# A change to a kernel

A Trainium2 kernel in raw Bass. Each change is traced through the code before it is run; then its result is given, and at the end why.

## The inputs

From the reference program:

~~~python
kernel_name = 'mk_dlrm_tower_d1_rec_r8_e80de9'
~~~

The reference program's inputs, by name, type and shape:

~~~text
dense_ctx: float32 [1024, 16]
ids: int32 [1024, 32]
tbl_0: float32 [125000, 64]
tbl_1: float32 [125000, 64]
tbl_2: float32 [1000, 64]
tbl_3: float32 [1000, 64]
tbl_4: float32 [1250, 64]
tbl_5: float32 [125000, 64]
tbl_6: float32 [12500, 64]
tbl_7: float32 [1250, 64]
tbl_8: float32 [1250, 64]
tbl_9: float32 [1000, 64]
tbl_10: float32 [12500, 64]
tbl_11: float32 [1250, 64]
tbl_12: float32 [1250, 64]
tbl_13: float32 [1000, 64]
tbl_14: float32 [1000, 64]
tbl_15: float32 [1000, 64]
tbl_16: float32 [1250, 64]
tbl_17: float32 [12500, 64]
tbl_18: float32 [1000, 64]
tbl_19: float32 [1250, 64]
tbl_20: float32 [12500, 64]
tbl_21: float32 [1000, 64]
tbl_22: float32 [12500, 64]
tbl_23: float32 [1000, 64]
tbl_24: float32 [1250, 64]
tbl_25: float32 [1000, 64]
tbl_26: float32 [1000, 64]
tbl_27: float32 [12500, 64]
tbl_28: float32 [1000, 64]
tbl_29: float32 [1250, 64]
tbl_30: float32 [1000, 64]
tbl_31: float32 [1000, 64]
W_top1: float32 [544, 512]
b_top1: float32 [512]
W_top2: float32 [512, 256]
b_top2: float32 [256]
W_top3: float32 [256, 1]
L0_rec_kernels: float32 [496, 64, 64]
~~~

## The kernel

This version passes the check below.

~~~python
import concourse.bass as bass
from concourse import mybir
from contextlib import ExitStack
PART = 128
B = 1024
F = 32
D = 64
NF = F // 2
DENSE = 16
H1, H2 = 512, 256
HB = 512
HALVES = B // HB
BT = HB // PART
GROUP = 4
ROWS = 32
PER_Z = GROUP * (ROWS // 2)
DENSE_ROW = 8
def tile_order():
    order = []
    for i in range(F - 2, -1, -1):
        ms = list(range((i + 1) // 2, NF))
        order += [(i, m) for m in (ms if i % 2 else ms[::-1])]
    return order
TILES = tile_order()
UNITS = len(TILES) // 2
for _u in range(UNITS):
    if TILES[2 * _u][1] > TILES[2 * _u + 1][1]:
        TILES[2 * _u], TILES[2 * _u + 1] = TILES[2 * _u + 1], TILES[2 * _u]
Z_TILES = len(TILES) // PER_Z + 1
K_COLS = len(TILES) * PART
K_CHUNK = 1024
K_CHUNKS = K_COLS // K_CHUNK
TILES_A_CHUNK = K_CHUNK // PART
def z_row(t):
    g = t // GROUP
    return t // PER_Z, ROWS * (t % GROUP) + 2 * (g % (ROWS // 2))
def build(nc, ids, tables, kmat, dense_t, w1, b1, w2, b2, w3, out):
    fp32, fp32r, i32 = mybir.dt.float32, mybir.dt.float32r, mybir.dt.int32
    ALU, ACT = mybir.AluOpType, mybir.ActivationFunctionType
    T_SLOTS = 3
    P_SLOTS = 4
    X_SLOTS = 8
    XA_SLOTS = 2
    PAIR_ROWS = 2 * D
    N1, N2 = H1 // PART, H2 // PART
    z_dram = nc.dram_tensor("z_scratch", (Z_TILES, PART, B), fp32, kind="Internal").ap()
    with ExitStack() as ctx:
        def sb(name, shape, dt=fp32):
            return ctx.enter_context(nc.sbuf_tensor(name, shape, dt))
        def sem(name):
            return ctx.enter_context(nc.semaphore(name))
        k_split = sb("k_split", [PART, K_COLS], fp32r)
        x2 = sb("x2", [PART, NF, HB])
        prod = sb("prod", [PART, P_SLOTS, 2 * HB])
        x_high = sb("x_high", [PART, XA_SLOTS, HB], fp32r)
        x_low = sb("x_low", [PART, XA_SLOTS, HB], fp32r)
        x_nat = sb("x_nat", [PART, X_SLOTS, BT, PAIR_ROWS])
        x_dup = sb("x_dup", [PART, BT, 2, D])
        z_out = sb("z_out", [PART, HB])
        ids_all = sb("ids_all", [PART, HALVES * BT * F], i32)
        ids_now = sb("ids_now", [PART, BT * F], i32)
        ident = sb("ident", [PART, PART])
        SEL0 = ROWS - 2
        select = sb("select", [PART, SEL0 + ROWS])
        b1_sb = sb("b1_sb", [PART, N1])
        b2_sb = sb("b2_sb", [PART, N2])
        w3_sb = sb("w3_sb", [PART, N2])
        t_ps = ctx.enter_context(nc.psum_tensor("t_ps", [PART, T_SLOTS, 2 * HB], fp32))
        z_ps = ctx.enter_context(nc.psum_tensor("z_ps", [PART, HB], fp32))
        xt_ps = ctx.enter_context(nc.psum_tensor("xt_ps", [PART, HB], fp32))
        w_flat = x_nat[:, :, :, :].rearrange("p s b c -> p (s b c)")
        w1_sb = w_flat[:, 0:Z_TILES * H1].rearrange("p (k n) -> p k n", n=H1)
        w2_sb = w_flat[:, Z_TILES * H1:Z_TILES * H1 + N1 * H2].rearrange("p (k n) -> p k n", n=H2)
        x2_flat = x2[:, :, :].rearrange("p m b -> p (m b)")
        z_sb = x2_flat[:, 0:Z_TILES * B].rearrange("p (k b) -> p k b", b=B)
        p_flat = prod[:, :, :].rearrange("p s b -> p (s b)")
        x2_left = x2_flat[:, Z_TILES * B:]
        h1_sb = [f[:, 0:N1 * HB].rearrange("p (n b) -> p n b", b=HB) for f in (p_flat, x2_left)]
        y_sb = p_flat[0:1, (N1 + N2) * HB:(N1 + N2) * HB + B]
        h2_sb = [f[:, N1 * HB:(N1 + N2) * HB].rearrange("p (n b) -> p n b", b=HB) for f in (p_flat, x2_left)]
        s_small = sem("small_loaded")
        s_kraw = [sem(f"k_raw_loaded{n}") for n in range(P_SLOTS)]
        s_khigh = sem("k_high_ready")
        s_klow = sem("k_low_ready")
        s_const = sem("constants_ready")
        s_ids = sem("ids_now_ready")
        s_pairs = sem("pool_went_on")
        s_gather = [[sem(f"gathered{n}_{r}") for r in range(2)] for n in range(X_SLOTS)]
        s_dup = sem("x_dup_ready")
        s_xt = sem("x_transposed")
        s_x2 = sem("x2_ready")
        s_xlow = sem("x_low_ready")
        s_main = sem("t_ready")
        s_prod = sem("prod_ready")
        s_sum = sem("sums_done")
        s_xsum = sem("x_sums_done")
        s_zout = sem("z_out_ready")
        s_zstore = sem("z_stored")
        s_zfree = sem("z_out_free")
        s_weights = sem("weights_loaded")
        s_zload = sem("z_loaded")
        s_layer = sem("layer_outputs_in_psum")
        s_act = sem("layer_outputs_in_sbuf")
        s_out = sem("out_stored")
        DUP_CREDIT = 2 * X_SLOTS
        XT_CREDIT = 1
        PROD_CREDIT = T_SLOTS
        SUM_CREDIT = P_SLOTS // 2
        XSUM_CREDIT = 1
        ZOUT_CREDIT = 2
        ZFREE_CREDIT = 1
        SUMS = len(TILES) // GROUP
        SUMS_A_Z = PER_Z // GROUP
        SPLITS = F - 1
        LAST_Z = Z_TILES - 1
        units_until = {i: max(n for n, (j, _) in enumerate(TILES) if j == i) // 2 + 1 for i in range(F - 1)}
        first_unit = {i: min(n for n, (j, _) in enumerate(TILES) if j == i) // 2 for i in range(F - 1)}
        plan = []
        prepped, summed = F, 0
        for u in range(UNITS):
            i_now = min(TILES[2 * u][0], TILES[2 * u + 1][0])
            own = [n for n, (i, _) in enumerate(TILES) if i == i_now]
            while prepped > i_now:
                prepped -= 1
                plan.append(("feature", prepped))
            plan.append(("unit", u))
            if i_now > 0 and prepped == i_now and 2 * u + 1 >= own[len(own) // 2]:
                prepped -= 1
                plan.append(("feature", prepped))
            if u % 2 == 0 and u >= 2:
                plan.append(("sum", summed))
                summed += 1
            if u == UNITS - 5:
                plan.append(("embedding sums", 0))
        while summed < SUMS:
            plan.append(("sum", summed))
            summed += 1
        z_order = []
        for what, n in plan:
            if what == "sum" and n % SUMS_A_Z == SUMS_A_Z - 1:
                z_order.append(n // SUMS_A_Z)
            elif what == "embedding sums":
                z_order.append(LAST_Z)
        LAYERS = [(1, hb, n) for hb in range(HALVES) for n in range(N1)]
        LAYERS += [(2, hb, n) for hb in range(HALVES) for n in range(N2)]
        LAYERS += [(3, hb, 0) for hb in range(HALVES)]
        BANKS = 2 * T_SLOTS
        def bank(q):
            return t_ps[:, q % BANKS // 2, q % 2 * HB:q % 2 * HB + HB]
        block = ctx.enter_context(nc.Block())
        @block.sync
        def _(sp):
            sp.dma_start(ids_all[:, :], ids).then_inc(s_small, 16)
            for slot in range(P_SLOTS):
                for half in range(2):
                    sp.dma_start(prod[D * half:D * half + D, slot, :], kmat[slot]).then_inc(s_kraw[slot], 16)
            sp.dma_start(b1_sb[:, :], b1).then_inc(s_small, 16)
            sp.dma_start(b2_sb[:, :], b2).then_inc(s_small, 16)
            sp.dma_start(w3_sb[:, :], w3).then_inc(s_small, 16)
            with sp.Fori(1, K_CHUNKS // P_SLOTS) as r:
                for slot in range(P_SLOTS):
                    sp.wait_ge(s_klow, r * P_SLOTS + (slot + 1 - P_SLOTS))
                    src = kmat[bass.ds(r * P_SLOTS + slot, 1)].rearrange("c p n -> (c p) n")
                    for half in range(2):
                        sp.dma_start(prod[D * half:D * half + D, slot, :], src).then_inc(s_kraw[slot], 16)
            with sp.Fori(0, HALVES) as h:
                for n, zt in enumerate(z_order):
                    sp.wait_ge(s_zout, h * Z_TILES + (n + 1 + ZOUT_CREDIT))
                    sp.dma_start(z_dram[zt][:, bass.ds(h * HB, HB)], z_out[:, :]).then_inc(s_zstore, 16)
                    sp.wait_ge(s_zstore, h * (16 * Z_TILES) + 16 * (n + 1))
                    sp.sem_inc(s_zfree, 1)
            sp.wait_ge(s_dup, HALVES * F + DUP_CREDIT)
            sp.dma_start(w1_sb, w1).then_inc(s_weights, 16)
            sp.dma_start(w2_sb, w2).then_inc(s_weights, 16)
            sp.wait_ge(s_prod, HALVES * UNITS + PROD_CREDIT)
            sp.wait_ge(s_xsum, HALVES + XSUM_CREDIT)
            for zt in range(LAST_Z):
                sp.dma_start(z_sb[:, zt, :], z_dram[zt]).then_inc(s_zload, 16)
            lo, hi = DENSE_ROW, DENSE_ROW + DENSE
            sp.dma_start(z_sb[0:lo, LAST_Z, :], z_dram[LAST_Z][0:lo, :]).then_inc(s_zload, 16)
            sp.dma_start(z_sb[lo:hi, LAST_Z, :], dense_t).then_inc(s_zload, 16)
            sp.dma_start(z_sb[hi:PART, LAST_Z, :], z_dram[LAST_Z][hi:PART, :]).then_inc(s_zload, 16)
            sp.wait_ge(s_act, len(LAYERS))
            sp.dma_start(out, y_sb[:, :]).then_inc(s_out, 16)
            sp.wait_ge(s_out, 16)
        @block.gpsimd
        def _(pool):
            nc.gpsimd.memset(ident[:, :], 0.0).then_inc(s_const, 1)
            nc.gpsimd.memset(select[:, :], 0.0).then_inc(s_const, 1)
            pool.wait_ge(s_small, 64)
            nc.gpsimd.tensor_copy(ids_now[:, :], ids_all[:, 0:BT * F]).then_inc(s_ids, 1)
            pool.wait_ge(s_const, 2)
            nc.gpsimd.affine_select(out=ident[:, :], in_=ident[:, :], compare_op=ALU.not_equal, fill=1.0,
                                    base=0, pattern=[[-1, PART]], channel_multiplier=1).then_inc(s_const, 1)
            pool.wait_ge(s_const, 3)
            nc.gpsimd.memset(select[0:D, SEL0:SEL0 + 1], 1.0).then_inc(s_const, 1)
            pool.wait_ge(s_const, 4)
            nc.gpsimd.memset(select[D:PART, SEL0 + 1:SEL0 + 2], 1.0).then_inc(s_const, 1)
            pool.sem_inc(s_dup, DUP_CREDIT)
            pool.sem_inc(s_xt, XT_CREDIT)
            pool.sem_inc(s_prod, PROD_CREDIT)
            pool.sem_inc(s_sum, SUM_CREDIT)
            pool.sem_inc(s_xsum, XSUM_CREDIT)
            pool.sem_inc(s_zout, ZOUT_CREDIT)
            pool.sem_inc(s_zfree, ZFREE_CREDIT)
            with pool.Fori(0, HALVES) as h:
                pool.wait_ge(s_ids, h + 1)
                pool.sem_inc(s_pairs, 1)
                for n in range(NF):
                    m, slot = NF - 1 - n, n % X_SLOTS
                    pool.wait_ge(s_dup, h * F + 2 * (n + 1))
                    pool.sem_inc(s_pairs, 1)
                    for r in (1, 0):
                        f = 2 * m + r
                        for bt in range(BT):
                            nc.gpsimd.indirect_dma_start(
                                x_nat[:, slot, bt, D * r:D * r + D], None, tables[f],
                                bass.IndirectOffsetOnAxis(ap=ids_now[:, bt * F + f:bt * F + f + 1], axis=0),
                            ).then_inc(s_gather[slot][r], 16)
                for slot in range(X_SLOTS):
                    for r in range(2):
                        pool.wait_ge(s_gather[slot][r], (h + 1) * (16 * BT * NF // X_SLOTS))
                        pool.sem_inc(s_pairs, 1)
                nc.gpsimd.tensor_copy(ids_now[:, :], ids_all[:, bass.ds((HALVES - 1 - h) * (BT * F), BT * F)])\
                    .then_inc(s_ids, 1)
        @block.scalar
        def _(act):
            with act.Fori(0, K_CHUNKS // P_SLOTS) as r:
                for slot in range(P_SLOTS):
                    act.wait_ge(s_kraw[slot], (r + 1) * 32)
                    nc.scalar.activation(k_split[:, bass.ds((r * P_SLOTS + slot) * K_CHUNK, K_CHUNK)],
                                         prod[:, slot, :], ACT.Copy).then_inc(s_khigh, 1)
            with act.Fori(0, HALVES) as h:
                def feature(i):
                    m, slot = i // 2, (NF - 1 - i // 2) % X_SLOTS
                    act.wait_ge(s_gather[slot][i % 2],
                                h * (16 * BT * NF // X_SLOTS) + 16 * BT * ((NF - 1 - m) // X_SLOTS + 1))
                    act.wait_ge(s_xt, h * F + (F - 1 - i + XT_CREDIT))
                    rows = x_nat[:, slot, :, D * (i % 2):D * (i % 2) + D]
                    nc.scalar.activation(x_dup[:, :, :, :], rows.unsqueeze(2).broadcast_to([PART, BT, 2, D]),
                                         ACT.Copy).then_inc(s_dup, 1)
                    if i < F - 1:
                        if i + 2 < F - 1:
                            act.wait_ge(s_main, h * UNITS + units_until[i + 2])
                        act.wait_ge(s_xt, h * F + (F - i + XT_CREDIT))
                        nc.scalar.activation(x_high[:, i % XA_SLOTS, :], xt_ps[:, :], ACT.Copy)
                    else:
                        act.wait_ge(s_prod, h * UNITS + PROD_CREDIT)
                        act.wait_ge(s_xsum, h + XSUM_CREDIT)
                        act.wait_ge(s_xt, h * F + (F - i + XT_CREDIT))
                    rows = slice(D * (i % 2), D * (i % 2) + D)
                    nc.scalar.activation(x2[rows, i // 2, :], xt_ps[rows, :], ACT.Copy).then_inc(s_x2, 1)
                def z_tile(n, src):
                    act.wait_ge(s_zfree, h * Z_TILES + (n + ZFREE_CREDIT))
                    nc.scalar.activation(z_out[:, :], src[:, :], ACT.Copy).then_inc(s_zout, 1)
                n = 0
                for what, k in plan:
                    if what == "feature":
                        feature(k)
                    elif what == "sum" and k % SUMS_A_Z == SUMS_A_Z - 1:
                        act.wait_ge(s_sum, h * SUMS + (k + 1 + SUM_CREDIT))
                        z_tile(n, z_ps)
                        n += 1
                    elif what == "embedding sums":
                        act.wait_ge(s_xsum, h + (1 + XSUM_CREDIT))
                        z_tile(n, xt_ps)
                        n += 1
            act.wait_ge(s_small, 64)
            for q, (layer, hb, n) in enumerate(LAYERS):
                act.wait_ge(s_layer, q + 1)
                if layer == 1:
                    nc.scalar.activation(h1_sb[hb][:, n, :], bank(q), ACT.Relu, bias=b1_sb[:, n:n + 1]).then_inc(s_act, 1)
                elif layer == 2:
                    nc.scalar.activation(h2_sb[hb][:, n, :], bank(q), ACT.Relu, bias=b2_sb[:, n:n + 1]).then_inc(s_act, 1)
                else:
                    nc.scalar.activation(y_sb[0:1, hb * HB:hb * HB + HB], bank(q)[0:1, :], ACT.Copy).then_inc(s_act, 1)
        @block.vector
        def _(dve):
            with dve.Fori(0, K_CHUNKS // P_SLOTS) as r:
                for slot in range(P_SLOTS):
                    dve.wait_ge(s_khigh, r * P_SLOTS + (slot + 1))
                    low = k_split[D:PART, bass.ds((r * P_SLOTS + slot) * K_CHUNK, K_CHUNK)]
                    nc.vector.tensor_tensor(low, prod[D:PART, slot, :], low.bitcast(fp32), ALU.subtract).then_inc(s_klow, 1)
            with dve.Fori(0, HALVES) as h:
                waiting = []
                def low_part():
                    i = waiting.pop(0)
                    dve.wait_ge(s_x2, h * F + (F - i))
                    nc.vector.tensor_tensor(x_low[:, i % XA_SLOTS, :], xt_ps[:, :],
                                            x_high[:, i % XA_SLOTS, :].bitcast(fp32), ALU.subtract).then_inc(s_xlow, 1)
                for what, k in plan:
                    if what == "feature" and k < F - 1:
                        if waiting:
                            low_part()
                        waiting.append(k)
                    if what != "unit":
                        continue
                    (ia, ma), (ib, mb) = TILES[2 * k], TILES[2 * k + 1]
                    if waiting and waiting[0] >= min(ia, ib):
                        low_part()
                    dve.wait_ge(s_main, h * UNITS + (k + 1))
                    if k == first_unit[min(ia, ib)]:
                        dve.wait_ge(s_x2, h * F + (F - min(ia, ib)))
                    if k % 2 == 0:
                        dve.wait_ge(s_sum, h * SUMS + (k // 2 + 1))
                    if ma == mb:
                        xj = x2[:, ma:ma + 1, :].broadcast_to([PART, 2, HB])
                    else:
                        xj = x2[:, ma:mb + 1, :]
                    view = lambda t: t.rearrange("p (t b) -> p t b", b=HB)
                    nc.vector.tensor_tensor(view(prod[:, k % P_SLOTS, :]), view(t_ps[:, k % T_SLOTS, :]), xj,
                                            ALU.mult).then_inc(s_prod, 1)
                    if waiting:
                        low_part()
        @block.tensor
        def _(pe):
            pe.wait_ge(s_const, 5)
            with pe.Fori(0, HALVES) as h:
                def feature(i):
                    pe.wait_ge(s_dup, h * F + (F - i + DUP_CREDIT))
                    if i == F - 1:
                        pe.wait_ge(s_zout, h * Z_TILES + 1)
                    else:
                        pe.wait_ge(s_x2, h * F + (F - 1 - i))
                        if i < F - 2:
                            pe.wait_ge(s_xlow, h * SPLITS + (F - 2 - i))
                    for bt in range(BT):
                        last = nc.tensor.transpose(xt_ps[:, bt * PART:bt * PART + PART],
                                                   x_dup[:, bt, :, :].rearrange("p r d -> p (r d)"), ident[:, :])
                    last.then_inc(s_xt, 1)
                def unit(u):
                    pe.wait_ge(s_prod, h * UNITS + max(u + 1, PROD_CREDIT))
                    for t in (2 * u, 2 * u + 1):
                        i, m = TILES[t]
                        if u == first_unit[i]:
                            pe.wait_ge(s_xlow, h * SPLITS + (F - 1 - i))
                        if t % TILES_A_CHUNK == 0:
                            pe.wait_ge(s_klow, t // TILES_A_CHUNK + 1)
                        dst = t_ps[:, u % T_SLOTS, t % 2 * HB:t % 2 * HB + HB]
                        weights = k_split[:, t * PART:t * PART + PART]
                        nc.tensor.matmul(dst, weights, x_high[:, i % XA_SLOTS, :], start=True, stop=False)
                        last = nc.tensor.matmul(dst, weights, x_low[:, i % XA_SLOTS, :], start=False, stop=True)
                    last.then_inc(s_main, 1)
                def selector(k):
                    return select[:, SEL0 - 2 * k:SEL0 - 2 * k + ROWS]
                def sum_round(g):
                    pe.wait_ge(s_prod, h * UNITS + (2 * g + 2 + PROD_CREDIT))
                    k = g % SUMS_A_Z
                    if g == 0:
                        pe.wait_ge(s_zout, h * Z_TILES + ZOUT_CREDIT)
                    elif k == 0:
                        pe.wait_ge(s_zout, h * Z_TILES + (z_order.index(g // SUMS_A_Z - 1) + 1 + ZOUT_CREDIT))
                    for c in range(GROUP):
                        u = 2 * g + c // 2
                        last = nc.tensor.matmul(z_ps[ROWS * c:ROWS * c + ROWS, :], selector(k),
                                                prod[:, u % P_SLOTS, c % 2 * HB:c % 2 * HB + HB],
                                                start=(k == 0), stop=(k == SUMS_A_Z - 1))
                    last.then_inc(s_sum, 1)
                def embedding_sums():
                    pe.wait_ge(s_x2, h * F + F)
                    pe.wait_ge(s_xlow, h * SPLITS + SPLITS)
                    for m in range(NF):
                        k, c = m // GROUP, m % GROUP
                        last = nc.tensor.matmul(xt_ps[ROWS * c:ROWS * c + ROWS, :], selector(k), x2[:, m, :],
                                                start=(k == 0), stop=(k == NF // GROUP - 1))
                    last.then_inc(s_xsum, 1)
                steps = {"feature": feature, "unit": unit, "sum": sum_round, "embedding sums": lambda _: embedding_sums()}
                for what, k in plan:
                    steps[what](k)
            pe.wait_ge(s_weights, 32)
            pe.wait_ge(s_zload, 16 * (Z_TILES + 2))
            pe.wait_ge(s_prod, HALVES * UNITS + PROD_CREDIT)
            need = {2: N1, 3: N2}
            for q, (layer, hb, n) in enumerate(LAYERS):
                ready = q - BANKS + 1
                if layer > 1:
                    ready = max(ready, 1 + max(p for p, (la, b, _) in enumerate(LAYERS) if (la, b) == (layer - 1, hb)))
                if ready > 0:
                    pe.wait_ge(s_act, ready)
                lots, rows = {1: (Z_TILES, PART), 2: (N1, PART), 3: (N2, 1)}[layer]
                for k in range(lots):
                    if layer == 1:
                        w, x = w1_sb[:, k, n * PART:n * PART + PART], z_sb[:, k, hb * HB:hb * HB + HB]
                    elif layer == 2:
                        w, x = w2_sb[:, k, n * PART:n * PART + PART], h1_sb[hb][:, k, :]
                    else:
                        w, x = w3_sb[:, k:k + 1], h2_sb[hb][:, k, :]
                    last = nc.tensor.matmul(bank(q)[0:rows, :], w, x, start=(k == 0), stop=(k == lots - 1))
                last.then_inc(s_layer, 1)
def kernel(**inputs):
    import numpy as np
    import concourse.bacc as bacc
    from concourse.bass_utils import run_bass_kernel_spmd
    given = {k: np.asarray(v) for k, v in inputs.items()}
    pair = {}
    for i in range(F):
        for j in range(i + 1, F):
            pair[i, j] = len(pair)
    kernels = given["L0_rec_kernels"]
    kmat = np.zeros((len(TILES), D, 2, D), kernels.dtype)
    w_top1 = given["W_top1"]
    w1 = np.zeros((Z_TILES, PART, H1), w_top1.dtype)
    for t, (i, m) in enumerate(TILES):
        zt, row = z_row(t)
        for r in range(2):
            if 2 * m + r > i:
                p = pair[i, 2 * m + r]
                kmat[t, :, r] = kernels[p]
                w1[zt, row + r] = w_top1[F + p]
    for f in range(F):
        m = f // 2
        w1[-1, ROWS * (m % GROUP) + 2 * (m // GROUP) + f % 2] = w_top1[f]
    w1[-1, DENSE_ROW:DENSE_ROW + DENSE] = w_top1[F + len(pair):]
    kmat = kmat.reshape(K_CHUNKS, TILES_A_CHUNK, D, PART).transpose(0, 2, 1, 3).reshape(K_CHUNKS, D, K_CHUNK)
    arrays = {
        "ids": given["ids"].reshape(HALVES * BT, PART, F).transpose(1, 0, 2).reshape(PART, -1),
        "kmat": kmat,
        "dense_t": given["dense_ctx"].T,
        "w1": w1.transpose(1, 0, 2),
        "b1": given["b_top1"].reshape(-1, PART).T,
        "w2": given["W_top2"].reshape(-1, PART, H2).transpose(1, 0, 2),
        "b2": given["b_top2"].reshape(-1, PART).T,
        "w3": given["W_top3"].reshape(-1, PART).T,
        **{f"tbl_{f}": given[f"tbl_{f}"] for f in range(F)},
    }
    arrays = {f"in_{k}": np.ascontiguousarray(v) for k, v in arrays.items()}
    nc = bacc.Bacc("TRN2", target_bir_lowering=False, num_devices=1)
    aps = {k[3:]: nc.dram_tensor(k, a.shape, mybir.dt.from_np(a.dtype), kind="ExternalInput").ap()
           for k, a in arrays.items()}
    out = nc.dram_tensor("out_y", (1, B), mybir.dt.float32, kind="ExternalOutput").ap()
    tables = [aps.pop(f"tbl_{f}") for f in range(F)]
    build(nc, tables=tables, out=out, **aps)
    result = run_bass_kernel_spmd(nc, [arrays], core_ids=[0])
    return result.results[0]["out_y"].reshape(B, 1)
~~~

## The check

Each version is built for the chip and then run in the instruction-level simulator with its race detector on. The run must end, and the outputs must be finite and agree with the reference within bounds. A version can fail by a data race, a semaphore race, a deadlock, NaN or inf, wrong values, a read of memory that it has not written, or a refusal by the build. The simulator fills memory that was never written with NaN and refuses most reads of bytes that still belong to an earlier tile.

## Change 1, to the kernel above

~~~diff
--- before.py
+++ after.py
@@ -70,14 +70,20 @@
         xt_ps = ctx.enter_context(nc.psum_tensor("xt_ps", [PART, HB], fp32))
         w_flat = x_nat[:, :, :, :].rearrange("p s b c -> p (s b c)")
         w1_sb = w_flat[:, 0:Z_TILES * H1].rearrange("p (k n) -> p k n", n=H1)
-        w2_sb = w_flat[:, Z_TILES * H1:Z_TILES * H1 + N1 * H2].rearrange("p (k n) -> p k n", n=H2)
-        x2_flat = x2[:, :, :].rearrange("p m b -> p (m b)")
-        z_sb = x2_flat[:, 0:Z_TILES * B].rearrange("p (k b) -> p k b", b=B)
-        p_flat = prod[:, :, :].rearrange("p s b -> p (s b)")
-        x2_left = x2_flat[:, Z_TILES * B:]
-        h1_sb = [f[:, 0:N1 * HB].rearrange("p (n b) -> p n b", b=HB) for f in (p_flat, x2_left)]
-        y_sb = p_flat[0:1, (N1 + N2) * HB:(N1 + N2) * HB + B]
-        h2_sb = [f[:, N1 * HB:(N1 + N2) * HB].rearrange("p (n b) -> p n b", b=HB) for f in (p_flat, x2_left)]
+        w2_sb = w_flat[:, Z_TILES * H1:Z_TILES * H1 + N1 * H2]
+        h1_sb = prod[:, :, :].rearrange("p s (t b) -> p (s t) b", b=HB)
+        h2_sb = x2[:, 0:HALVES * N2, :]
+        y_sb = x2[0:1, HALVES * N2:HALVES * N2 + HALVES, :]
+        def parts(at, n):
+            return k_split[:, at:at + n], k_split[:, at + n:at + 2 * n]
+        at_z = 2 * Z_TILES * H1
+        at_w2 = at_z + 2 * HALVES * Z_TILES * HB
+        at_h1 = at_w2 + 2 * N1 * H2
+        w1_parts = [parts(2 * k * H1, H1) for k in range(Z_TILES)]
+        z_parts = [[parts(at_z + 2 * (hb * Z_TILES + k) * HB, HB) for k in range(Z_TILES)] for hb in range(HALVES)]
+        w2_parts = parts(at_w2, N1 * H2)
+        h1_parts = [parts(at_h1 + 2 * q * HB, HB) for q in range(HALVES * N1)]
+        MLP_COLS = at_h1 + 2 * HALVES * N1 * HB
         s_small = sem("small_loaded")
         s_kraw = [sem(f"k_raw_loaded{n}") for n in range(P_SLOTS)]
         s_khigh = sem("k_high_ready")
@@ -98,7 +104,11 @@
         s_zstore = sem("z_stored")
         s_zfree = sem("z_out_free")
         s_weights = sem("weights_loaded")
-        s_zload = sem("z_loaded")
+        s_zload = [sem(f"z_loaded{hb}") for hb in range(HALVES)]
+        s_high = sem("mlp_operands_high")
+        s_low = sem("mlp_operands_low")
+        s_h1high = sem("h1_high")
+        s_h1low = sem("h1_low")
         s_layer = sem("layer_outputs_in_psum")
         s_act = sem("layer_outputs_in_sbuf")
         s_out = sem("out_stored")
@@ -127,7 +137,7 @@
             if i_now > 0 and prepped == i_now and 2 * u + 1 >= own[len(own) // 2]:
                 prepped -= 1
                 plan.append(("feature", prepped))
-            if u % 2 == 0 and u >= 2:
+            if u % 2 == 1 and u >= 3:
                 plan.append(("sum", summed))
                 summed += 1
             if u == UNITS - 5:
@@ -141,12 +151,28 @@
                 z_order.append(n // SUMS_A_Z)
             elif what == "embedding sums":
                 z_order.append(LAST_Z)
+        Z_KEPT = z_order[-1]
+        z_loads = [(0, zt) for zt in z_order] + [(1, zt) for zt in z_order[:-1]]
+        z_slot = {key: NF - 1 - n for n, key in enumerate(z_loads)}
+        def x2_free(m):
+            return max(u for u in range(UNITS) if m in (TILES[2 * u][1], TILES[2 * u + 1][1])) + 1
+        def z_raw(hb, zt):
+            return x2[:, z_slot[hb, zt], :] if (hb, zt) in z_slot else z_out[:, :]
+        SPLIT = [x for zt in z_order for x in (("w1", 0, zt), ("z", 0, zt))]
+        SPLIT += [("w2", 0, 0)] + [("z", 1, zt) for zt in z_order]
+        def split_operands(kind, hb, k):
+            if kind == "w1":
+                return w1_sb[:, k, :], w1_parts[k]
+            if kind == "w2":
+                return w2_sb, w2_parts
+            return z_raw(hb, k), z_parts[hb][k]
         LAYERS = [(1, hb, n) for hb in range(HALVES) for n in range(N1)]
         LAYERS += [(2, hb, n) for hb in range(HALVES) for n in range(N2)]
         LAYERS += [(3, hb, 0) for hb in range(HALVES)]
-        BANKS = 2 * T_SLOTS
+        BANKS = 2 * T_SLOTS + 2
         def bank(q):
-            return t_ps[:, q % BANKS // 2, q % 2 * HB:q % 2 * HB + HB]
+            q = q % BANKS
+            return t_ps[:, q // 2, q % 2 * HB:q % 2 * HB + HB] if q < 2 * T_SLOTS else (z_ps, xt_ps)[q % 2][:, :]
         block = ctx.enter_context(nc.Block())
         @block.sync
         def _(sp):
@@ -169,19 +195,8 @@
                     sp.dma_start(z_dram[zt][:, bass.ds(h * HB, HB)], z_out[:, :]).then_inc(s_zstore, 16)
                     sp.wait_ge(s_zstore, h * (16 * Z_TILES) + 16 * (n + 1))
                     sp.sem_inc(s_zfree, 1)
-            sp.wait_ge(s_dup, HALVES * F + DUP_CREDIT)
-            sp.dma_start(w1_sb, w1).then_inc(s_weights, 16)
-            sp.dma_start(w2_sb, w2).then_inc(s_weights, 16)
-            sp.wait_ge(s_prod, HALVES * UNITS + PROD_CREDIT)
-            sp.wait_ge(s_xsum, HALVES + XSUM_CREDIT)
-            for zt in range(LAST_Z):
-                sp.dma_start(z_sb[:, zt, :], z_dram[zt]).then_inc(s_zload, 16)
-            lo, hi = DENSE_ROW, DENSE_ROW + DENSE
-            sp.dma_start(z_sb[0:lo, LAST_Z, :], z_dram[LAST_Z][0:lo, :]).then_inc(s_zload, 16)
-            sp.dma_start(z_sb[lo:hi, LAST_Z, :], dense_t).then_inc(s_zload, 16)
-            sp.dma_start(z_sb[hi:PART, LAST_Z, :], z_dram[LAST_Z][hi:PART, :]).then_inc(s_zload, 16)
             sp.wait_ge(s_act, len(LAYERS))
-            sp.dma_start(out, y_sb[:, :]).then_inc(s_out, 16)
+            sp.dma_start(out, y_sb).then_inc(s_out, 16)
             sp.wait_ge(s_out, 16)
         @block.gpsimd
         def _(pool):
@@ -223,13 +238,29 @@
                         pool.sem_inc(s_pairs, 1)
                 nc.gpsimd.tensor_copy(ids_now[:, :], ids_all[:, bass.ds((HALVES - 1 - h) * (BT * F), BT * F)])\
                     .then_inc(s_ids, 1)
+            pool.wait_ge(s_dup, HALVES * F + DUP_CREDIT)
+            pool.dma_start(w1_sb, w1).then_inc(s_weights, 16)
+            pool.dma_start(w2_sb, w2).then_inc(s_weights, 16)
+            pool.wait_ge(s_xsum, HALVES + XSUM_CREDIT)
+            for hb, zt in z_loads:
+                m = z_slot[hb, zt]
+                pool.wait_ge(s_prod, (HALVES - 1) * UNITS + x2_free(m) + PROD_CREDIT)
+                pool.wait_ge(s_zstore, 16 * (hb * Z_TILES + z_order.index(zt) + 1))
+                src = z_dram[zt][:, hb * HB:hb * HB + HB]
+                if zt < LAST_Z:
+                    pool.dma_start(x2[:, m, :], src).then_inc(s_zload[hb], 16)
+                else:
+                    lo, hi = DENSE_ROW, DENSE_ROW + DENSE
+                    pool.dma_start(x2[0:lo, m, :], src[0:lo, :]).then_inc(s_zload[hb], 16)
+                    pool.dma_start(x2[lo:hi, m, :], dense_t[:, hb * HB:hb * HB + HB]).then_inc(s_zload[hb], 16)
+                    pool.dma_start(x2[hi:PART, m, :], src[hi:PART, :]).then_inc(s_zload[hb], 16)
         @block.scalar
         def _(act):
             with act.Fori(0, K_CHUNKS // P_SLOTS) as r:
                 for slot in range(P_SLOTS):
                     act.wait_ge(s_kraw[slot], (r + 1) * 32)
-                    nc.scalar.activation(k_split[:, bass.ds((r * P_SLOTS + slot) * K_CHUNK, K_CHUNK)],
-                                         prod[:, slot, :], ACT.Copy).then_inc(s_khigh, 1)
+                    nc.scalar.copy(k_split[:, bass.ds((r * P_SLOTS + slot) * K_CHUNK, K_CHUNK)],
+                                   prod[:, slot, :]).then_inc(s_khigh, 1)
             with act.Fori(0, HALVES) as h:
                 def feature(i):
                     m, slot = i // 2, (NF - 1 - i // 2) % X_SLOTS
@@ -237,22 +268,21 @@
                                 h * (16 * BT * NF // X_SLOTS) + 16 * BT * ((NF - 1 - m) // X_SLOTS + 1))
                     act.wait_ge(s_xt, h * F + (F - 1 - i + XT_CREDIT))
                     rows = x_nat[:, slot, :, D * (i % 2):D * (i % 2) + D]
-                    nc.scalar.activation(x_dup[:, :, :, :], rows.unsqueeze(2).broadcast_to([PART, BT, 2, D]),
-                                         ACT.Copy).then_inc(s_dup, 1)
+                    nc.scalar.copy(x_dup[:, :, :, :], rows.unsqueeze(2).broadcast_to([PART, BT, 2, D])).then_inc(s_dup, 1)
                     if i < F - 1:
                         if i + 2 < F - 1:
                             act.wait_ge(s_main, h * UNITS + units_until[i + 2])
                         act.wait_ge(s_xt, h * F + (F - i + XT_CREDIT))
-                        nc.scalar.activation(x_high[:, i % XA_SLOTS, :], xt_ps[:, :], ACT.Copy)
+                        nc.scalar.copy(x_high[:, i % XA_SLOTS, :], xt_ps[:, :])
                     else:
                         act.wait_ge(s_prod, h * UNITS + PROD_CREDIT)
                         act.wait_ge(s_xsum, h + XSUM_CREDIT)
                         act.wait_ge(s_xt, h * F + (F - i + XT_CREDIT))
                     rows = slice(D * (i % 2), D * (i % 2) + D)
-                    nc.scalar.activation(x2[rows, i // 2, :], xt_ps[rows, :], ACT.Copy).then_inc(s_x2, 1)
+                    nc.scalar.copy(x2[rows, i // 2, :], xt_ps[rows, :]).then_inc(s_x2, 1)
                 def z_tile(n, src):
                     act.wait_ge(s_zfree, h * Z_TILES + (n + ZFREE_CREDIT))
-                    nc.scalar.activation(z_out[:, :], src[:, :], ACT.Copy).then_inc(s_zout, 1)
+                    nc.scalar.copy(z_out[:, :], src[:, :]).then_inc(s_zout, 1)
                 n = 0
                 for what, k in plan:
                     if what == "feature":
@@ -265,15 +295,28 @@
                         act.wait_ge(s_xsum, h + (1 + XSUM_CREDIT))
                         z_tile(n, xt_ps)
                         n += 1
+            act.wait_ge(s_weights, 32)
+            act.wait_ge(s_main, HALVES * UNITS)
+            for kind, hb, k in SPLIT:
+                if kind == "z" and k == z_order[0]:
+                    act.wait_ge(s_zload[hb], 16 * (sum(b == hb for b, _ in z_loads) + 2))
+                raw, (high, _) = split_operands(kind, hb, k)
+                if raw is z_out:
+                    act.wait_ge(s_zout, HALVES * Z_TILES + ZOUT_CREDIT)
+                nc.scalar.copy(high, raw).then_inc(s_high, 1)
             act.wait_ge(s_small, 64)
+            act.wait_ge(s_prod, HALVES * UNITS + PROD_CREDIT)
+            act.wait_ge(s_sum, HALVES * SUMS + SUM_CREDIT)
             for q, (layer, hb, n) in enumerate(LAYERS):
                 act.wait_ge(s_layer, q + 1)
                 if layer == 1:
-                    nc.scalar.activation(h1_sb[hb][:, n, :], bank(q), ACT.Relu, bias=b1_sb[:, n:n + 1]).then_inc(s_act, 1)
+                    nc.scalar.activation(h1_sb[:, q, :], bank(q), ACT.Relu, bias=b1_sb[:, n:n + 1]).then_inc(s_act, 1)
+                    act.wait_ge(s_act, q + 1)
+                    nc.scalar.copy(h1_parts[q][0], h1_sb[:, q, :]).then_inc(s_h1high, 1)
                 elif layer == 2:
-                    nc.scalar.activation(h2_sb[hb][:, n, :], bank(q), ACT.Relu, bias=b2_sb[:, n:n + 1]).then_inc(s_act, 1)
+                    nc.scalar.activation(h2_sb[:, hb * N2 + n, :], bank(q), ACT.Relu, bias=b2_sb[:, n:n + 1]).then_inc(s_act, 1)
                 else:
-                    nc.scalar.activation(y_sb[0:1, hb * HB:hb * HB + HB], bank(q)[0:1, :], ACT.Copy).then_inc(s_act, 1)
+                    nc.scalar.copy(y_sb[0:1, hb, :], bank(q)[0:1, :]).then_inc(s_act, 1)
         @block.vector
         def _(dve):
             with dve.Fori(0, K_CHUNKS // P_SLOTS) as r:
@@ -312,6 +355,14 @@
                                             ALU.mult).then_inc(s_prod, 1)
                     if waiting:
                         low_part()
+            for n, item in enumerate(SPLIT):
+                raw, (high, low) = split_operands(*item)
+                dve.wait_ge(s_high, n + 1)
+                nc.vector.tensor_tensor(low, raw, high.bitcast(fp32), ALU.subtract).then_inc(s_low, 1)
+            for q in range(HALVES * N1):
+                high, low = h1_parts[q]
+                dve.wait_ge(s_h1high, q + 1)
+                nc.vector.tensor_tensor(low, h1_sb[:, q, :], high.bitcast(fp32), ALU.subtract).then_inc(s_h1low, 1)
         @block.tensor
         def _(pe):
             pe.wait_ge(s_const, 5)
@@ -367,25 +418,36 @@
                 steps = {"feature": feature, "unit": unit, "sum": sum_round, "embedding sums": lambda _: embedding_sums()}
                 for what, k in plan:
                     steps[what](k)
-            pe.wait_ge(s_weights, 32)
-            pe.wait_ge(s_zload, 16 * (Z_TILES + 2))
+            def product(dst, w, x, cols, first, last_one):
+                (wh, wl), (xh, xl) = w, x
+                nc.tensor.matmul(dst, wh[:, cols], xh, start=first, stop=False)
+                nc.tensor.matmul(dst, wl[:, cols], xh, start=False, stop=False)
+                return nc.tensor.matmul(dst, wh[:, cols], xl, start=False, stop=last_one)
             pe.wait_ge(s_prod, HALVES * UNITS + PROD_CREDIT)
-            need = {2: N1, 3: N2}
-            for q, (layer, hb, n) in enumerate(LAYERS):
-                ready = q - BANKS + 1
-                if layer > 1:
-                    ready = max(ready, 1 + max(p for p, (la, b, _) in enumerate(LAYERS) if (la, b) == (layer - 1, hb)))
-                if ready > 0:
-                    pe.wait_ge(s_act, ready)
-                lots, rows = {1: (Z_TILES, PART), 2: (N1, PART), 3: (N2, 1)}[layer]
-                for k in range(lots):
-                    if layer == 1:
-                        w, x = w1_sb[:, k, n * PART:n * PART + PART], z_sb[:, k, hb * HB:hb * HB + HB]
-                    elif layer == 2:
-                        w, x = w2_sb[:, k, n * PART:n * PART + PART], h1_sb[hb][:, k, :]
-                    else:
-                        w, x = w3_sb[:, k:k + 1], h2_sb[hb][:, k, :]
-                    last = nc.tensor.matmul(bank(q)[0:rows, :], w, x, start=(k == 0), stop=(k == lots - 1))
+            pe.wait_ge(s_zout, HALVES * Z_TILES + ZOUT_CREDIT)
+            for hb in range(HALVES):
+                for k in z_order:
+                    pe.wait_ge(s_low, SPLIT.index(("z", hb, k)) + 1)
+                    for n in range(N1):
+                        last = product(bank(hb * N1 + n), w1_parts[k], z_parts[hb][k],
+                                       slice(n * PART, n * PART + PART), k == z_order[0], k == z_order[-1])
+                        if k == z_order[-1]:
+                            last.then_inc(s_layer, 1)
+            for hb in range(HALVES):
+                for n in range(N2):
+                    q = LAYERS.index((2, hb, n))
+                    pe.wait_ge(s_act, q - BANKS + 1)
+                    for k in range(N1):
+                        pe.wait_ge(s_h1low, hb * N1 + k + 1)
+                        last = product(bank(q), w2_parts, h1_parts[hb * N1 + k],
+                                       slice(k * H2 + n * PART, k * H2 + n * PART + PART), k == 0, k == N1 - 1)
+                    last.then_inc(s_layer, 1)
+            for hb in range(HALVES):
+                q = LAYERS.index((3, hb, 0))
+                pe.wait_ge(s_act, LAYERS.index((2, hb, N2 - 1)) + 1)
+                for k in range(N2):
+                    last = nc.tensor.matmul(bank(q)[0:1, :], w3_sb[:, k:k + 1], h2_sb[:, hb * N2 + k, :],
+                                            start=(k == 0), stop=(k == N2 - 1))
                 last.then_inc(s_layer, 1)
 def kernel(**inputs):
     import numpy as np
~~~

### Trace

1. Diff, in order:
 - Views: `w2_sb` becomes flat. `h1_sb` is all of `prod`, `h2_sb` is `x2` slots 0..3, `y_sb` is `x2` slots 4..5. High/low parts live in `k_split`.
 - Semaphores: `s_zload` becomes a list; `s_high`, `s_low`, `s_h1high`, `s_h1low` are new.
 - Plan: sums move to odd `u >= 3`.
 - New tables `z_loads`, `z_slot`, `x2_free`, `SPLIT`; `BANKS` goes from 6 to 8 and takes in `z_ps` and `xt_ps`.
 - SP loses the weight and z loads; Pool gains them.
 - ACT: `activation(Copy)` becomes `copy`; a split loop and h1 copies are added.
 - DVE: two subtraction loops are added.
 - PE: the MLP uses three products per operand pair.

2. Sizes. There are 256 tiles, `UNITS`=128, `Z_TILES`=5, `K_COLS`=32768. `at_z`=5120, `at_w2`=5120+10240=15360, `at_h1`=15360+2048=17408, `MLP_COLS`=17408+8192=25600. That is below 32768, and no SBUF tensor is added. `w1_sb` takes columns 0..2559 of `x_nat` and `w2_sb` 2560..3583, of 4096.

3. Plan shift. Sum g now follows unit 2g+3. Sum 0 follows unit 3, sum 30 unit 63, sum 62 unit 127, and sum 63 the loop. DVE unit 2j waits for sum j-2, which PE issues after unit 2j-1 and before unit 2j. Sum g needs prod 2g+1, while unit 2g+3 needed only prod 2g. Can this close a cycle? Of the sums, DVE unit 2g+1 needs only sum g-2 and earlier, so no cycle forms. Prod slot k%4 is still released by the sum of unit k-4.

4. z order. Sums 15, 31, 47 give tiles 0, 1, 2. The embedding step after unit 123 gives tile 4, and sum 63 gives tile 3. `z_order`=[0,1,2,4,3]. The nine loads use slots 15 down to 7; (1,3) is absent, so `z_raw(1,3)` returns `z_out[:, :]`.

5. Are the `x2` slots free at load? For i=0 the tile pairs run from m=15 down to 0 in units 120..127. `x2_free(15)`=121 and `x2_free(7)`=125, and Pool waits `s_prod` 128+121+3=252 for the first. The embedding matmuls read all slots, and `s_xsum >= 3` covers both halves. That closes the WAR.

6. DRAM reads. Pool waits `s_zstore` 16*(hb*5+index+1): 16 first, 80 for (0,3), 144 for (1,4). SP waits for each store before the next, so no two stores in flight share the count. The skill's DMA page warns of exactly that sharing, and it does not arise here. The last store writes columns 512.. of tile 3 while Pool reads columns 0..511, so the bytes are disjoint.

7. Load counts. hb 0: five tiles with tile 4 split in three, 7*16=112; ACT waits 16*(5+2)=112. hb 1: four tiles, 6*16=96, and the wait is 96. `s_weights` reaches 32 from two DMAs and is waited at the full total. Pool loads over `x_nat` after `s_dup` 64+16, so all duplicates have been made and `x_nat` has been read.

8. DMA shapes. `pool.dma_start(w2_sb, w2)` pairs [128,1024] with (128,4,256); `dma_start(out, y_sb)` pairs (1,1024) with [1,2,512]. Element counts and order agree. The Trainium skill does not say that a builder requires equal ranks, so this stays only a small risk.

9. `k_split` reuse. ACT waits `s_main >= 256`, after PE's last read of it. The `low` half is written by DVE after `s_high >= n+1`, so that is ordered too. PE waits `s_low` at the z item's index plus one; the matching w1 item comes earlier, and w2 is needed only after all of hb 1's z.

10. Banks. PE first waits `s_prod` 256+3, so `t_ps` has been read, and `s_zout` 10+2=12, so `z_ps` and `xt_ps` have been copied. Layer 1 fills banks 0..7, one accumulation group each. Layer 2 has q=8..11 and waits `s_act >= q-7`, so q=8 waits 1. Layer 3 has q=12,13, in banks 4 and 5, and waits 10 and 12. Every bank was evacuated.

11. h1. ACT waits `s_prod` and `s_sum` 128+2 before writing into `prod`. It writes Relu, then waits `s_act, q + 1` before its own copy reads the result. That own-engine wait is explicit. DVE follows with `s_h1high`, PE with `s_h1low`. `h2_sb` and `y_sb` use slots 0..5, away from raw slots 7..15. Closed. The total `s_act`=14 equals `len(LAYERS)`.

12. ACT's read of `z_out`. The last SPLIT item is ("z",1,3). The guard is `if raw is z_out: act.wait_ge(s_zout, ...)`. `raw` comes from `z_out[:, :]`, an access pattern made by indexing, while `z_out` is the tensor handle. The identity test is false, so the wait for 12 is never emitted. The instruction left is `nc.scalar.copy(high, raw)`, reading what ACT's own last `z_tile` wrote with `.then_inc(s_zout, 1)`.

13. Does another wait order it? After that write ACT waits `s_weights`, `s_main` 256, `s_zload[0]` 112, `s_zload[1]` 96. `s_zload[1]` depends on `s_zstore` 144, the fourth store of h=1, which needed `s_zout` 11, not 12. `s_weights` depends on `s_dup`; `s_main` comes from units before sum 63. None descends from the fifth z tile or from a later ACT instruction. SP and PE wait for 12, but neither signals ACT before this copy.

14. Does program order suffice? The skill's VectorE page says a same-engine read-after-write is not made safe by the drain, and reports the same for a ScalarE result used by the next op. It also says one intervening op removed the stale read on DVE; 19 split copies stand between here, so silicon would likely be right. The detector works on order, though. The code guards other own-engine pairs, Pool's `s_const` waits with a `tensor_copy` between, and `s_act, q + 1`. This pair alone has no completion wait.

15. Weighing. Counts, banks, slots and ranges close. The unguarded ACT write and read of `z_out` is present on every schedule and would be reported as unordered access. Residual doubt is whether the detector grants in-order completion over many instructions, and the DMA rank mismatch. A race report is forecast.

Verdict before the run: it fails with a data race (chance of passing: 35 in 100).

### Result

The version failed with a data race.

~~~text
RaceCondition: Single-core race (core 0)
READ(z_out) without proper synchronization with prior op WRITE(z_out) which is Activation instruction #232, but this READ is only synchronized with Activation instructions through #231.
Prior Instruction I-1199 : ACT TensorCopy wait:S[z_out_free]>=R[Activation_tmp_1196] out=[dt.float32@z_out_set:[[512, 128], [1, 512]]] in=[dt.float32@z_ps_set:[[512, 128], [1, 512]]]  update:S[z_out_ready]++1
Current Instruction I-1221 : ACT TensorCopy out=[dt.float32r@k_split_set+13312:[[32768, 128], [1, 512]]] in=[dt.float32@z_out_set:[[512, 128], [1, 512]]]  update:S[mlp_operands_high]++1
~~~

## Trying a fix

Step 12 found it: I-1199 is the last `z_tile` copy, ACT instruction #232, and I-1221 the ("z", 1, 3) copy into `k_split_set+13312`, synchronized only through #231. The wait for 12 must actually be emitted, so the guard should test for absence from `z_slot`.

~~~diff
--- before.py
+++ after.py
@@ -302,5 +302,5 @@
                     act.wait_ge(s_zload[hb], 16 * (sum(b == hb for b, _ in z_loads) + 2))
                 raw, (high, _) = split_operands(kind, hb, k)
-                if raw is z_out:
+                if kind == "z" and (hb, k) not in z_slot:
                     act.wait_ge(s_zout, HALVES * Z_TILES + ZOUT_CREDIT)
                 nc.scalar.copy(high, raw).then_inc(s_high, 1)
~~~

Only (1, 3) is missing from `z_slot`, so one wait is added. `s_zout` reaches 2 + 10 = 12 with I-1199's own increment, before this copy, so no cycle forms. DVE's read of `z_out` follows through `s_high`. The layers behind the copy now get their first full check; their bank and count waits close on recount, leaving the output shapes and numerical bounds as the main doubt. Chance of passing: 87 in 100.

The patched version passed the check.

The run confirms that the wait for 12 closes the race and that the layers behind it agree with the reference in the simulator; the patched version was not run on a chip. The patch cures the fault: the guard is now true for ("z", 1, 3), and the read follows the write's completion. It adds that one needed wait and gives up no part of the change.

## Why change 1 failed

Even on one engine, a read needs synchronization with the completion of the prior write; the message supplies this rule. Before the change ACT never read `z_out`: SP waited for `s_zout`, stored the tile, and the layers read a copy reloaded from `z_dram`.

Harm on a chip was not tested. The Trainium skill's VectorE page reports stale same-engine reads by the next op, and one intervening DVE op removed them. Fifteen ACT copies stand between here, so harm seems unlikely; that is an inference, since the op named there is a DVE op.

The trace in hindsight. The forecast before the first run was right, by the real cause. Step 12 decided it, and step 13 showed that no other wait covers the fifth z tile, which the message confirms.

Step 14 is false in "19 split copies stand between here": `SPLIT` has 10+1+5 = 16 items, so 15 copies come before the last. Step 1 is too wide in "the MLP uses three products per operand pair": layers 1 and 2 do, while layer 3 still issues one matmul per pair, on `w3_sb` and `h2_sb`.

The result settles step 15's doubt whether the detector grants in-order completion: it does not for this pair. Step 8's doubt about DMA ranks is settled too, since the patched version keeps those DMAs, builds and passes. Steps 8 and 15 rested partly on unknown behaviour of the builder and checker.

To carry over. When a conditional wait guards a reused buffer, evaluate its Python condition for the very item it is meant for: an identity test between a sliced view and its tensor is false and drops the wait. Then check that the read, even on the same engine, still comes after a wait that follows the write's completion, directly or through another engine's signal, or, on the same engine, after an explicit drain between the two.
